# A change to a kernel

A Trainium2 kernel in raw Bass. Each change is traced through the code before it is run; then its result is given, and at the end why.

## The inputs

The reference program's inputs, by name, type and shape:

~~~text
L0_attn_x: float32 [4, 1024, 1024]
L0_attn_wq_w: float32 [1024, 1024]
L0_attn_wq_b: float32 [1024]
L0_attn_wk_w: float32 [1024, 256]
L0_attn_wk_b: float32 [256]
L0_attn_wv_w: float32 [1024, 256]
L0_attn_wv_b: float32 [256]
L0_attn_wo_w: float32 [1024, 1024]
L0_attn_wo_b: float32 [1024]
L0_ffn_router_w: float32 [4, 1024]
L0_ffn_A: float32 [4, 16, 1024]
L0_ffn_B: float32 [4, 1024, 16]
L0_c: float32 [4, 1024]
L0_wmod: float32 [1024, 6144]
~~~

## The kernel

This version passes the check below. Parts that the changes do not touch are left out, as marked.

~~~python
from contextlib import ExitStack
import concourse.bass as bass
from concourse import mybir
ALU = mybir.AluOpType
ACT = mybir.ActivationFunctionType
F32 = mybir.dt.float32
F32R = mybir.dt.float32r
BF16 = mybir.dt.bfloat16
AX_X = mybir.AxisListType.X
P = 128
EPS = 1e-5
GATE_FLOOR = 0.25
def is_int(i, value):
    return isinstance(i, int) and i == value
def adaln_block(nc, x, w_q, w_k, w_v, w_o, b_q, b_k, b_v, b_o, lora_in, lora_out, c_t, w_mod, ident_in, earlier_in, out):
    NTOK, D = x.shape
    NB = c_t.shape[2]
    S = NTOK // NB
    KT = D // P
    NKV = w_k.shape[1]
    HD = 32
    REP = D // NKV
    G = NKV // HD
    E = 4
    R = lora_out.shape[0] // E
    BLK = 512
# ... lines 27 to 29 left out
    NIT = NB * G
    q_hi_d = nc.dram_tensor("q_hi_d", (NIT, P, S), F32, kind="Internal").ap()
# ... lines 32 to 36 left out
    mod_raw_d = nc.dram_tensor("mod_raw_d", (4, NB, D), F32, kind="Internal").ap()
    mod_gate_d = nc.dram_tensor("mod_gate_d", (4, NB, D), F32, kind="Internal").ap()
    with ExitStack() as whole:
        def keep(name, shape, dt):
            return whole.enter_context(nc.sbuf_tensor(name, shape, dt))
        ident = keep("ident", [P, P], F32)
# ... lines 43 to 48 left out
def project(nc, x, w_q, w_k, w_v, b_q, b_k, b_v, c_t, w_mod, ident_in, ident,
            q_hi_d, q_lo_d, k_hi_d, k_lo_d, v_d, mod_raw_d, mod_gate_d):
    NTOK, D = x.shape
    NB = c_t.shape[2]
    KT = D // P
    NKV = w_k.shape[1]
    KVT = NKV // P
    HD = 32
    G = NKV // HD
    NW = D + 2 * NKV
    BLK = 512
    HALF = 256
# ... lines 61 to 67 left out
    OBANKS = 4
# ... lines 69 to 101 left out
    with ExitStack() as ctx:
        def sb(name, shape, dt):
            return ctx.enter_context(nc.sbuf_tensor(name, shape, dt))
        def sem(name):
            return ctx.enter_context(nc.semaphore(name))
# ... lines 107 to 128 left out
        eps = sb("eps", [P, 1], F32)
# ... lines 130 to 132 left out
        t_ps = ctx.enter_context(nc.psum_tensor("t_ps", [P, 2, 512], F32))
        o_ps = ctx.enter_context(nc.psum_tensor("o_ps", [P, OBANKS, 512], F32))
        m_ps = ctx.enter_context(nc.psum_tensor("m_ps", [P, 512], F32))
# ... lines 136 to 150 left out
        waited = sem("waited")
        ln_step = sem("ln_step")
# ... lines 153 to 156 left out
        o_ready = sem("o_ready")
        o_taken = sem("o_taken")
# ... lines 159 to 169 left out
        with nc.Block() as block:
            @block.sync
            def _(sp):
                def fetch(half):
                    if not is_int(half, 0):
                        sp.wait_ge(turned, half * KT)
                    sp.dma_start(xn[:, :, :], x[bass.ds(half * HALF, HALF), :].rearrange("(t p) d -> p t d", p=P))\
                      .then_inc(x_in, 16)
                sp.dma_start(cs[:, :, :], c_t).then_inc(small_in, 16)
                sp.dma_start(ident[:, :], ident_in).then_inc(small_in, 16)
                sp.dma_start(bias_qk[:, 0:QG], b_q).then_inc(small_in, 16)
                sp.dma_start(bias_qk[:, QG:QK], b_k).then_inc(small_in, 16)
                sp.dma_start(bias_v[:, :], b_v.partition_broadcast(P)).then_inc(small_in, 16)
                for ch in range(MOD_CHUNKS):
# ... lines 184 to 189 left out
                    sp.dma_start(stage[:, ch % SLOTS, :], w_mod_t[:, ch // 2, (ch % 2) * D:(ch % 2 + 1) * D])\
# ... lines 191 to 207 left out
                def do(i, b, par, evs, vec):
                    cols = slice(par * BLK, (par + 1) * BLK)
                    for ev in evs:
                        if ev == ("fetch", 0) and is_int(i, 0):
# ... lines 212 to 214 left out
                        elif ev[0] == "group" and ev[1] < QK:
# ... lines 216 to 224 left out
                            sp.dma_start(dst_hi[rows, cols], o_hi[:, g % 2, :].bitcast(F32)).then_inc(qk_out[g % 2], 16)
                            sp.wait_ge(o_lo_done, i * QK + (g + 1))
                            sp.dma_start(dst_lo[rows, cols], o_lo[:, g % 2, :].bitcast(F32)).then_inc(qk_out[g % 2], 16)
                        elif ev[0] == "group":
                            v = ev[1] - QK
                            sp.wait_ge(o_taken, i * NG + (ev[1] + 1))
# ... lines 231 to 233 left out
                        elif ev[0] == "rows":
                            if ev == ("rows", 0) and is_int(vec, 0):
                                sp.wait_ge(wkv_lo_done, KT)
                            sp.wait_ge(stage_used, vec * (2 * SLOTS) + (MOD_CHUNKS + ev[1] * SLOTS))
                            for s in range(SLOTS):
                                sp.dma_start(stage[:, s, :],
                                             w_mod_t[:, ev[1] * SLOTS + s, bass.ds(vec * D + 2 * D, D)])\
                                  .then_inc(stage_in[s], 16)
                        elif ev == ("mod", 1):
                            sp.wait_ge(row_ready, vec + 1)
                            for j in range(4):
                                src = slice(32 * j, 32 * j + 25, 8)
                                for d, t in ((mod_raw_d, mrow), (mod_gate_d, mgate)):
                                    dst = d.rearrange("v b n -> (v b) n")[bass.ds(vec * NB, NB),
# ... lines 248 to 253 left out
                sp.wait_ge(row_out, 16 * 8 * NB)
            @block.scalar
            def _(act):
                act.wait_ge(small_in, 80)
                nc.scalar.activation(ce[:, :, :], cs[:, :, :], ACT.Exp, scale=-1.0).then_inc(c_exp, 1)
                def weights(ch):
                    slot, kt = ch % SLOTS, ch % KT
                    act.wait_ge(stage_in[slot], w_count(ch))
                    cols = slice(0, D) if ch < KT else slice(D, NW)
                    nc.scalar.copy(w_hi[:, kt, cols], stage[:, slot, 0:cols.stop - cols.start])\
                      .then_inc(w_hi_done, 1)
                def do(i, b, par, evs, vec):
                    for ev in evs:
                        if ev[0] == "stats":
                            half = i * 2 + (2 + ev[1])
                            act.wait_ge(stats_done, half + 1)
                            nc.scalar.activation(std[:, :], mv[:, :, 1], ACT.Sqrt, bias=eps[:, 0:1])\
# ... lines 271 to 273 left out
                        elif ev[0] == "turn":
                            hf, kt = ev[1:]
                            tile = tile_at(i, hf, kt)
                            if kt == 0 and hf == 0 and not is_int(i, -1):
                                act.wait_ge(o_ready, i * NG)
                            act.wait_ge(h_ready, tile + 1)
                            nc.scalar.copy(h_hi[:, 1 - par, kt, hf * HALF:(hf + 1) * HALF], h_f[:, bank_at(i, hf, kt), :])\
                              .then_inc(h_hi_done, 1)
                        elif ev[0] == "group" and ev[1] < QK:
                            g = ev[1]
                            act.wait_ge(o_taken, i * NG + (g + 1))
                            act.wait_ge(qk_out[g % 2], i * (32 * QK // 2) + 32 * (g // 2))
                            nc.scalar.copy(o_hi[:, g % 2, :], o_f[:, g % 2, :]).then_inc(o_hi_done, 1)
# ... lines 287 to 289 left out
            def _(pool):
                def weights(ch):
                    slot, kt = ch % SLOTS, ch % KT
                    pool.wait_ge(w_hi_done, ch + 1)
                    nc.gpsimd.tensor_tensor(w_lo[:, kt, D:NW], stage[:, slot, 0:NW - D],
                                            w_hi[:, kt, D:NW].bitcast(F32),
                                            ALU.subtract).then_inc(wkv_lo_done, 1)
                def do(i, b, par, evs, vec):
                    for ev in evs:
                        if ev[0] == "turn":
                            hf, kt = ev[1:]
                            tile = tile_at(i, hf, kt)
                            cols = slice(hf * HALF, (hf + 1) * HALF)
                            pool.wait_ge(h_hi_done, tile + 1)
                            nc.gpsimd.tensor_tensor(h_lo[:, 1 - par, kt, cols], h_f[:, bank_at(i, hf, kt), :],
                                                    h_hi[:, 1 - par, kt, cols].bitcast(F32), ALU.subtract)\
# ... lines 306 to 308 left out
                        elif ev[0] == "group" and ev[1] < QK:
                            g = ev[1]
                            pool.wait_ge(o_hi_done, i * QK + (g + 1))
                            nc.gpsimd.tensor_tensor(o_lo[:, g % 2, :], o_f[:, g % 2, :],
                                                    o_hi[:, g % 2, :].bitcast(F32), ALU.subtract)\
# ... lines 314 to 317 left out
            def _(dve):
                nc.vector.memset(eps[:, :], EPS)
                dve.wait_ge(c_exp, 1)
                nc.vector.tensor_scalar(cr[:, :, :], ce[:, :, :], 1.0, None, ALU.add).then_inc(c_step, 1)
# ... lines 322 to 324 left out
                nc.vector.tensor_tensor(cr[:, :, :], cs[:, :, :], ce[:, :, :], ALU.mult).then_inc(c_step, 1)
                dve.wait_ge(c_step, 3)
                nc.vector.tensor_copy(c_rep[:, :, :].rearrange("p k (b r) -> p k b r", b=NB),
                                      cr[:, :, :].unsqueeze(3).broadcast_to([P, KT, NB, 8])).then_inc(c_done, 1)
                def do(i, b, par, evs, vec):
                    for ev in evs:
                        if ev[0] == "stats":
                            half = i * 2 + (2 + ev[1])
                            xs = normed(i, ev[1])
                            if not is_int(i, -1):
                                dve.wait_ge(x_in, half * 16)
                            else:
                                dve.wait_ge(x1_in if ev[1] else x_in, 16)
                            for t in range(HT):
                                for c in range(2):
                                    last = nc.vector.bn_stats(stats[:, t, c, :], xs[:, t, c * 512:(c + 1) * 512])
                            last.then_inc(ln_step, 1)
                            dve.wait_ge(ln_step, half * 2 + 1)
                            dve.sem_inc(waited, 1)
                            for t in range(HT):
                                last = nc.vector.bn_aggr(mv[:, t, :], stats[:, t, :, :].rearrange("p c s -> p (c s)"))
                            last.then_inc(stats_done, 1)
                        elif ev[0] == "norm":
                            half = i * 2 + (2 + ev[1])
                            dve.wait_ge(std_done, half + 1)
                            nc.vector.reciprocal(rstd[:, :], std[:, :]).then_inc(ln_step, 1)
                            dve.wait_ge(ln_step, half * 2 + 2)
                            for t in range(HT):
                                xs = normed(i, ev[1])[:, t, :]
                                last = nc.vector.tensor_scalar(xs, xs, mv[:, t, 0:1], rstd[:, t:t + 1],
                                                               ALU.subtract, ALU.mult)
                            last.then_inc(xn_ready, 1)
                        elif ev[0] == "shift":
# ... lines 358 to 360 left out
                            m = t_ps[:, 0, :].rearrange("p (c v j b r) -> p v j c b r", c=KT // 2, v=2, j=2, b=NB)
                            nc.vector.tensor_copy(shift[:, :, :].rearrange("p (j c) b -> p j c b", j=2),
                                                  m[:, 0, :, :, :, 0])
                            nc.vector.tensor_scalar(scale1[:, :, :].rearrange("p (j c) b -> p j c b", j=2),
                                                    m[:, 1, :, :, :, 0], 1.0, None, ALU.add).then_inc(mod_step, 1)
                            dve.wait_ge(mod_step, 3)
                        elif ev[0] == "w" and ev[1] < KT:
                            ch = ev[1]
                            dve.wait_ge(w_hi_done, ch + 1)
                            nc.vector.tensor_tensor(w_lo[:, ch, 0:D], stage[:, ch % SLOTS, :],
                                                    w_hi[:, ch, 0:D].bitcast(F32), ALU.subtract)\
                              .then_inc(wq_lo_done, 1)
                        elif ev[0] == "turn":
# ... lines 374 to 377 left out
                            if not (is_int(i, -1) and kt == 0):
                                dve.wait_ge(h_lo_done, tile - 1)
                            at = b + par
                            nc.vector.tensor_scalar(h_f[:, bank, :], t_ps[:, bank, 0:HALF],
                                                    scale1[:, kt, bass.ds(at, 1)], shift[:, kt, bass.ds(at, 1)],
                                                    ALU.mult, ALU.add).then_inc(h_ready, 1)
                        elif ev[0] == "group":
                            g = ev[1]
                            dve.wait_ge(o_ready, i * NG + (g + 1))
                            bank = (par * NG + g) % OBANKS
                            if g < QK:
                                if not (is_int(i, 0) and g < 2):
                                    dve.wait_ge(o_lo_done, i * QK + (g - 1))
                                nc.vector.tensor_scalar(o_f[:, g % 2, :], o_ps[:, bank, :], bias_qk[:, g:g + 1],
                                                        None, ALU.add).then_inc(o_taken, 1)
                            else:
                                v = g - QK
                                dve.wait_ge(v_out[v % 2], i * (16 * VG // 2) + 16 * (v // 2))
                                nc.vector.tensor_tensor(v_f[:, v % 2, :], o_ps[:, bank, 0:NKV], bias_v[:, :],
                                                        ALU.add).then_inc(o_taken, 1)
                        elif ev == ("mod", 1):
# ... lines 399 to 406 left out
                            nc.vector.scalar_tensor_tensor(mmax[:, :], mrow[:, :], 0.0, mmax[:, :], ALU.is_ge, ALU.mult)
                            nc.vector.scalar_tensor_tensor(mmin[:, :], mrow[:, :], 0.0, mmin[:, :], ALU.is_lt, ALU.mult)\
                              .then_inc(row_step, 1)
                            dve.wait_ge(row_step, vec * 3 + 3)
                            nc.vector.tensor_tensor(mgate[:, :], mmax[:, :], mmin[:, :], ALU.add).then_inc(row_ready, 1)
# ... lines 412 to 414 left out
            def _(pe):
                pe.wait_ge(c_done, 1)
                for kt in range(KT):
# ... lines 418 to 420 left out
                    for j in range(4):
                        last = nc.tensor.matmul(m_ps[32 * j:32 * j + 32, :], c_rep[:, kt, :],
                                                stage[:, (2 * kt + j // 2) % SLOTS, (j % 2) * 512:(j % 2 + 1) * 512],
                                                start=kt == 0, stop=kt == KT - 1)
                    last.then_inc(stage_used, 2)
                def first_groups(kt):
                    pe.wait_ge(h_lo_done, 2 * kt + 2)
                    pe.wait_ge(wq_lo_done, kt + 1)
                    for g in range(OBANKS):
                        for n, (h, w) in enumerate(((h_hi, w_hi), (h_hi, w_lo), (h_lo, w_hi))):
                            last = nc.tensor.matmul(o_ps[:, g, :], w[:, kt, g * P:(g + 1) * P], h[:, 0, kt, :],
                                                    start=kt == 0 and n == 0, stop=kt == KT - 1 and n == 2)
                        if kt == KT - 1:
                            last.then_inc(o_ready, 1)
                def do(i, b, par, evs, vec):
                    for ev in evs:
                        if ev[0] == "turn":
                            hf, kt = ev[1:]
                            half = i * 2 + (2 + hf)
                            tile = tile_at(i, hf, kt)
                            pe.wait_ge(xn_ready, half + 1)
                            if not (is_int(i, -1) and kt == 0):
                                pe.wait_ge(h_ready, tile - 1)
                            for t in range(HT):
                                last = nc.tensor.transpose(t_ps[:, bank_at(i, hf, kt), t * P:(t + 1) * P],
                                                           normed(i, hf)[:, t, kt * P:(kt + 1) * P], ident[:, :])
                            last.then_inc(turned, 1)
                        elif ev[0] == "shift":
                            pe.wait_ge(mod_step, 1)
                            for c in range(KT // 2):
                                last = nc.tensor.transpose(t_ps[:, 0, c * P:(c + 1) * P],
                                                           o_f[:, 0, c * P:(c + 1) * P], ident[:, :])
                            last.then_inc(mod_step, 1)
# ... lines 454 to 457 left out
                        elif ev[0] == "group" and is_int(i, 0) and ev[1] < OBANKS:
                            pass
                        elif ev[0] == "group":
# ... lines 461 to 463 left out
                            if is_int(i, 0) and g == QG:
                                pe.wait_ge(wkv_lo_done, KT)
                            pe.wait_ge(o_taken, i * NG + (g - OBANKS + 1))
                            bank = (par * NG + g) % OBANKS
                            for kt in range(KT):
                                for n, (h, w) in enumerate(((h_hi, w_hi), (h_hi, w_lo), (h_lo, w_hi))):
                                    begin, end = kt == 0 and n == 0, kt == KT - 1 and n == 2
                                    if g < QK:
                                        last = nc.tensor.matmul(o_ps[:, bank, :], w[:, kt, g * P:(g + 1) * P],
                                                                h[:, par, kt, :], start=begin, stop=end)
                                    else:
                                        v = g - QK
                                        last = nc.tensor.matmul(o_ps[:, bank, 0:NKV],
                                                                h[:, par, kt, v * P:(v + 1) * P],
                                                                w[:, kt, D + NKV:NW], start=begin, stop=end)
                            last.then_inc(o_ready, 1)
                        elif ev[0] == "mod":
                            part = ev[1]
                            if part == 0 and not (is_int(vec, 0)):
                                pe.wait_ge(row_ready, vec)
                            for s in range(SLOTS):
                                pe.wait_ge(stage_in[s], vec * 32 + (stage_base[s] + 16 * (part + 1)))
                                for j in range(4):
                                    last = nc.tensor.matmul(m_ps[32 * j:32 * j + 32, 0:HALF],
# ... lines 488 to 491 left out
                                last.then_inc(stage_used, 1)
# ... lines 493 to 495 left out
def attend(nc, w_o, ident, wo_hi, wo_lo, q_hi_d, q_lo_d, k_hi_d, k_lo_d, v_d, att_d):
    NIT, _, S = q_hi_d.shape
    HD = 32
    REP = P // HD
    KT = w_o.shape[0] // P
    D = w_o.shape[1]
    SCALE = float(HD) ** -0.5
    QW = 512
# ... lines 504 to 537 left out
    assert all(ring[e][0] == "s" for step in PLAN for _, e in step[1:])
    def exists(pair, e):
        if isinstance(pair, int):
# ... lines 541 to 546 left out
    def below(i, value):
        return isinstance(i, int) and i < value
    with ExitStack() as ctx:
        def sb(name, shape, dt):
            return ctx.enter_context(nc.sbuf_tensor(name, shape, dt))
        def ps(name, shape):
            return ctx.enter_context(nc.psum_tensor(name, shape, F32))
        def sem(name):
            return ctx.enter_context(nc.semaphore(name))
# ... lines 556 to 560 left out
        ones = sb("ones", [P, HD], F32)
# ... lines 562 to 581 left out
        consts = sem("consts")
# ... lines 583 to 612 left out
        with nc.Block() as block:
            @block.sync
            def _(sp):
# ... lines 616 to 637 left out
                for part in range(2):
                    ks = slice(part * KT // 2, (part + 1) * KT // 2)
                    sp.dma_start(p_t[:, ks, 0:D // QW, :],
# ... lines 641 to 643 left out
                def do(pair, slot, it):
# ... lines 645 to 647 left out
                    if slot % 2 == 0 and not is_int(it, NIT - 1):
                        load_k(it + 1, 1 - u)
                    if below(pair, NPAIR - QR + 1) or not isinstance(pair, int):
# ... lines 651 to 653 left out
                    if slot % 2 == 1 and not is_int(it, NIT - 1):
# ... lines 655 to 662 left out
            def _(pool):
                nc.gpsimd.memset(ones[:, :], 1.0)
                nc.gpsimd.memset(m_parts[:, :, :, :], 0.0)
                nc.gpsimd.tensor_copy(ident_b[:, :], ident[:, :]).then_inc(consts, 1)
                for k in range(KT):
                    pool.wait_ge(wo_hi_done, k + 1)
                    nc.gpsimd.tensor_tensor(wo_lo[:, k, :], p_t[:, k, 0:D // QW, :].rearrange("p j n -> p (j n)"),
                                            wo_hi[:, k, :].bitcast(F32), ALU.subtract).then_inc(wo_lo_done, 1)
                def do(pair, slot, it):
                    total = p_sum[:, slot % 2, :, :]
                    for kt in range(1, SUMMED):
# ... lines 674 to 681 left out
                        nc.gpsimd.tensor_tensor(total, before, p_t[:, kt, :, :], ALU.add).then_inc(sum_done, 1)
                pairs(pool, do)
            @block.scalar
            def _(act):
                def put(pair, slot, e):
# ... lines 687 to 694 left out
                    nc.scalar.copy(q_st[STACK:ROWS, slot, jj, :], s_ps[STACK:ROWS, e % 2, :]).then_inc(m_put, 1)
                for k in range(KT):
                    act.wait_ge(wo_in[k // (KT // 2)], 16)
                    nc.scalar.copy(wo_hi[:, k, :], p_t[:, k, 0:D // QW, :].rearrange("p j n -> p (j n)"))\
                      .then_inc(wo_hi_done, 1)
                start(put)
                def take_num(pair):
# ... lines 702 to 704 left out
                    nc.scalar.copy(num_sb[:, :], num_ps[:, :]).then_inc(num_taken, 1)
# ... lines 706 to 727 left out
            def _(dve):
                nc.vector.memset(k_st[STACK:ROWS, :, :].bitcast(F32), 1.0).then_inc(consts, 1)
                dve.wait_ge(consts, 2)
                def entry(pair, slot, e):
# ... lines 732 to 745 left out
                    nc.vector.tensor_scalar(part[0], mx[:, jj, :], -1.0, None, ALU.mult).then_inc(m_step, 1)
                    dve.wait_ge(m_step, base + 1)
                    nc.vector.scalar_tensor_tensor(rest1[:, :], mx[:, jj, :], -1.0, part[0], ALU.mult,
                                                   ALU.subtract).then_inc(m_step, 1)
# ... lines 750 to 752 left out
                    nc.vector.tensor_tensor(rest2[:, :], rest1[:, :], part[1], ALU.subtract).then_inc(m_step, 1)
# ... lines 754 to 756 left out
                def divide(pair, par, piece):
# ... lines 758 to 764 left out
                    elif piece == 2:
                        dve.wait_ge(rden_step, pair * 2 + 1)
                        nc.vector.transpose(rden[:, :], rden_c[:, :].unsqueeze(2).broadcast_to([P, QW // 32, 32]))\
                          .then_inc(rden_step, 1)
                    else:
# ... lines 770 to 773 left out
                        nc.vector.tensor_tensor(a_sb[:, par, :], num_sb[:, :], rden[:, :], ALU.mult)\
# ... lines 775 to 785 left out
            def _(pe):
                pe.wait_ge(consts, 2)
                def entry(pair, slot, e):
                    if not exists(pair, e):
                        return
                    if is_int(pair, NPAIR):
# ... lines 792 to 803 left out
                    if ring[e][0] == "s":
                        jj, t = ring[e][1:]
                        for n in range(NQW):
                            last = nc.tensor.matmul(s_ps[:, e % 2, n * QW:(n + 1) * QW],
# ... lines 808 to 810 left out
                        last.then_inc(s_ready, 1)
                    else:
                        jj = ring[e][1]
                        pe.wait_ge(m_made, pair * HEADS + (jj + 1))
                        for t in range(NKT):
                            last = nc.tensor.matmul(s_ps[:, e % 2, t * P:(t + 1) * P],
                                                    m_parts[:, jj % HEADS, t, :], ident_b[:, :], start=True, stop=True)
                        last.then_inc(m_ready, 1)
# ... lines 819 to 828 left out
                def add_num(pair, slot, s):
# ... lines 830 to 835 left out
                    for c in range(REP):
                        last = nc.tensor.matmul(num_ps[c * HD:(c + 1) * HD, :], v_sb[:, slot // 2, s, :],
                                                p_t[:, s, c, :], start=s == 0, stop=s == NKT - 1)
                    last.then_inc(num_done, 1)
                def add_den(pair, s):
                    if s == SUMMED and not below(pair, 1):
                        pe.wait_ge(den_taken, pair)
                    for c in range(REP):
                        last = nc.tensor.matmul(den_ps[c * HD:(c + 1) * HD, :], ones[:, :], p_t[:, s, c, :],
                                                start=s == SUMMED, stop=False)
                    last.then_inc(den_done, 1)
                def add_sum(pair, par):
                    pe.wait_ge(sum_done, pair * SUMS + SUMS)
                    for c in range(REP):
                        last = nc.tensor.matmul(den_ps[c * HD:(c + 1) * HD, :], ones[:, :], p_sum[:, par, c, :],
                                                start=False, stop=True)
                    last.then_inc(sum_used, 1)
# ... lines 853 to 874 left out
                add_sum(NPAIR - 1, 1)
def finish(nc, x, b_o, lora_in, lora_out, earlier_in, ident, wo_hi, wo_lo, att_d, mod_raw_d, mod_gate_d, out):
    NTOK, D = x.shape
    KT = D // P
    NB = mod_raw_d.shape[1]
    G = att_d.shape[0] // NB
    E = 4
    ER = lora_out.shape[0]
    R = ER // E
    LORA_SCALE = 4.0
# ... lines 885 to 891 stand in the diff
        def ps(name, shape):
            return ctx.enter_context(nc.psum_tensor(name, shape, F32))
# ... lines 894 to 909 stand in the diff
        a_lo = sb("a_lo", [P, 2, KT, P], F32R)
        x_sb = sb("x_sb", [P, 4, D], F32)
        x1 = sb("x1", [P, XR, D], F32)
        xn = sb("xn2", [P, D], F32)
        h_t = sb("h_t", [P, 2, KT, P], F32)
        stats = sb("stats2", [P, 2, 6], F32)
        mv = sb("mv2", [P, 2], F32)
        std = sb("std2", [P, 1], F32)
        rstd = sb("rstd2", [P, 1], F32)
        mid = sb("mid", [P, ER + E], F32)
        above = sb("above", [P, E, E], F32)
        tied = sb("tied", [P, E, E], F32)
        rank = sb("rank", [P, E], F32)
        top = sb("top", [P, 1], F32)
        low = sb("low", [P, E], F32)
        ex = sb("ex", [P, E], F32)
# ... lines 926 to 933 stand in the diff
        d_ps = ps("d_ps", [P, HW])
        MID_T = slice(P, 2 * P)
        bo_in = sem("bo_in")
# ... lines 937 to 944 stand in the diff
        mod_turned = sem("mod_turned")
        a_in = [sem(f"a_in{u}") for u in range(2)]
        x_in = [sem(f"x_in{u}") for u in range(4)]
# ... lines 948 to 953 stand in the diff
        std_done = sem("std2_done")
        xn_ready = sem("xn2_ready")
        waited = sem("waited2")
        waited_pe = sem("waited_pe")
        turned = sem("turned2")
        h_ready = sem("h2_ready")
        mid_ready = sem("mid_ready")
        r_step = sem("r_step")
        low_ready = sem("low_ready")
        ex_done = sem("ex_done")
# ... lines 964 to 969 stand in the diff
        def slots(eng, do):
            for t in range(TPB):
                do(t, 0, t)
            with eng.Fori(1, NB) as b:
                for t in range(TPB):
                    do(b * TPB + t, b, t)
            for t in range(LAG):
                do(NT + t, NB, t)
        LAG = 4
        def tile_of(slot, b, t, lag):
            if isinstance(slot, int) and not 0 <= slot - lag < NT:
                return None
            return slot - lag, (b if t >= lag else b - 1), (t - lag) % TPB
        def batch(table, b):
            return table[:, bass.ds(b, 1), :].rearrange("p b n -> p (b n)")
        with nc.Block() as block:
            @block.sync
            def _(sp):
                for u in range(XR):
# ... lines 989 to 995 stand in the diff
                              .then_inc(mod_in, 16)
                        for b in range(NB):
                            sp.dma_start(ga[:, b, :], mod_gate_d[0, b, :].partition_broadcast(P)).then_inc(ga_in, 16)
# ... lines 999 to 1007 stand in the diff
                    if now:
                        T, b, t = now
                        u = t % 2
                        if not (is_int(T, 0) or is_int(T, 1)):
                            sp.wait_ge(a_lo_done, T - 1)
                        src = att_d.rearrange("i p s -> (i p) s")[bass.ds(b * (G * P), G * P), t * P:(t + 1) * P]
                        sp.dma_start(a_f[:, u, :, :], src.rearrange("(k p) s -> p k s", p=P)).then_inc(a_in[u], 16)
                        if not (isinstance(T, int) and T < 4):
                            sp.wait_ge(x1_ready, T - 3)
                        sp.dma_start(x_sb[:, t % 4, :], x[bass.ds(T * P, P), :]).then_inc(x_in[t % 4], 16)
                def both(slot, b, t):
                    do(slot, b, t)
                    if isinstance(slot, int):
                        tables(slot)
                    old = tile_of(slot, b, t, LAG)
                    if old:
                        T, _, t = old
                        sp.wait_ge(y_ready, T * 2 + 2)
                        sp.dma_start(out[bass.ds(T * P, P), :], x1[:, t % XR, :]).then_inc(y_out[t % XR], 16)
                slots(sp, both)
                for u in range(XR):
                    sp.wait_ge(y_out[u], 16 * NT // XR + 16)
            @block.gpsimd
            def _(pool):
                def do(slot, b, t):
                    now = tile_of(slot, b, t, 0)
                    if now:
                        T, b, t = now
                        u = t % 2
                        pool.wait_ge(a_hi_done, T + 1)
                        nc.gpsimd.tensor_tensor(a_lo[:, u, :, :], a_f[:, u, :, :], a_hi[:, u, :, :].bitcast(F32),
                                                ALU.subtract).then_inc(a_lo_done, 1)
                    if is_int(slot, 2):
                        pool.wait_ge(lora_loaded, LORA_LOADS)
# ... lines 1042 to 1050 stand in the diff
                def do(slot, b, t):
                    now = tile_of(slot, b, t, 0)
                    if now:
                        T, _, tt = now
                        u = tt % 2
                        act.wait_ge(a_in[u], (T - u) * 8 + 16)
                        if not (is_int(T, 0) or is_int(T, 1)):
                            act.wait_ge(o_ready, T * 2 - 2)
                        nc.scalar.copy(a_hi[:, u, :, :], a_f[:, u, :, :]).then_inc(a_hi_done, 1)
                    now = tile_of(slot, b, t, 2)
                    if now:
                        act.wait_ge(var_done, now[0] + 1)
                        nc.scalar.activation(std[:, :], mv[:, 1:2], ACT.Sqrt, bias=eps[:, 0:1]).then_inc(std_done, 1)
                    now = tile_of(slot, b, t, 3)
# ... lines 1065 to 1067 left out
                    now = tile_of(slot, b, t, 2)
                    if now:
                        T, bb, tt = now
                        act.wait_ge(mod_ready, 1)
                        act.wait_ge(turned, T + 1)
                        for kt in range(KT):
                            last = nc.scalar.activation(h_t[:, tt % 2, kt, :], t_ps[:, kt * P:(kt + 1) * P],
                                                        ACT.Identity, bias=batch(shift2, bb)[:, kt:kt + 1],
                                                        scale=batch(scale2, bb)[:, kt:kt + 1])
                        last.then_inc(h_ready, 1)
                    now = tile_of(slot, b, t, 3)
# ... lines 1079 to 1098 stand in the diff
                                        1.0, None, ALU.add).then_inc(mod_ready, 1)
                dve.wait_ge(ga_in, 16 * NB)
                def do(slot, b, t):
                    now = tile_of(slot, b, t, 2)
                    if now:
# ... lines 1104 to 1112 stand in the diff
                        dve.wait_ge(x1_ready, T + 1)
                        for c in range(2):
                            last = nc.vector.bn_stats(stats[:, c, :], xs[:, c * HW:(c + 1) * HW])
                        last.then_inc(ln_step, 1)
                        dve.wait_ge(ln_step, T * 3 + 2)
                        dve.sem_inc(waited, 1)
                        nc.vector.bn_aggr(mv[:, :], stats[:, :, :].rearrange("p c s -> p (c s)")).then_inc(var_done, 1)
                        dve.wait_ge(std_done, T + 1)
                        nc.vector.reciprocal(rstd[:, :], std[:, :]).then_inc(ln_step, 1)
                        dve.wait_ge(ln_step, T * 3 + 3)
                        if not is_int(T, 0):
# ... lines 1124 to 1129 stand in the diff
                        at = [0]
                        if is_int(T, 0):
                            dve.wait_ge(lora_loaded, LORA_LOADS)
                        def step(ins):
                            at[0] += 1
                            ins.then_inc(r_step, 1)
                            dve.wait_ge(r_step, T * STEPS + at[0])
                        STEPS = 9
                        dve.wait_ge(mid_ready, T + 1)
                        step(nc.vector.tensor_copy(mid[:, :], g_ps[:, 0:ER + E]))
                        logit = mid[:, ER:ER + E]
                        rows = logit.unsqueeze(2).broadcast_to([P, E, E])
                        cols = logit.unsqueeze(1).broadcast_to([P, E, E])
                        nc.vector.tensor_tensor(above[:, :, :], cols, rows, ALU.is_gt)
                        nc.vector.tensor_tensor(tied[:, :, :], cols, rows, ALU.is_equal)
                        step(nc.vector.tensor_reduce(top[:, :], logit, AX_X, ALU.max))
                        nc.vector.tensor_scalar(low[:, :], logit, top[:, 0:1], None, ALU.subtract).then_inc(low_ready, 1)
                        step(nc.vector.tensor_tensor(tied[:, :, :], tied[:, :, :], earlier[:, :, :], ALU.mult))
                        step(nc.vector.tensor_tensor(above[:, :, :], above[:, :, :], tied[:, :, :], ALU.add))
                        step(nc.vector.tensor_reduce(rank[:, :], above[:, :, :], AX_X, ALU.add))
                    now = tile_of(slot, b, t, 4)
                    if now:
                        add(now, 0)
                    if mids:
                        dve.wait_ge(ex_done, T + 1)
                        step(nc.vector.scalar_tensor_tensor(wts[:, :], rank[:, :], 2.0, ex[:, :], ALU.is_lt, ALU.mult))
                        step(nc.vector.reduce_sum(total[:, :], wts[:, :], AX_X))
                        step(nc.vector.reciprocal(top[:, :], total[:, :]))
                        step(nc.vector.tensor_scalar(gate[:, :], wts[:, :], top[:, 0:1], None, ALU.mult))
# ... lines 1159 to 1168 stand in the diff
                    T, _, tt = now
                    cols = slice(half * HW, (half + 1) * HW)
                    dve.wait_ge(d_ready, T * 2 + (half + 1))
                    nc.vector.tensor_tensor(x1[:, tt % XR, cols], d_ps[:, :], x1[:, tt % XR, cols], ALU.add)\
                      .then_inc(y_ready, 1)
# ... lines 1174 to 1180 stand in the diff
                    u = tt % 2
# ... lines 1182 to 1205 stand in the diff
                        project_half(proj, 0)
                        if is_int(proj[0], 0):
                            pe.wait_ge(mod_in, 32)
                            for v in range(2):
                                last = nc.tensor.transpose(t_ps[:, v * P:v * P + NB * KT], mod_rows[:, v, :],
                                                           ident[0:NB * KT, 0:NB * KT])
                            last.then_inc(mod_turned, 1)
                    if mids:
                        T, _, tt = mids
                        if is_int(T, 0):
                            pe.wait_ge(lora_loaded, LORA_LOADS)
                        pe.wait_ge(h_ready, T + 1)
                        if not is_int(T, 0):
                            pe.wait_ge(gmid_taken, T)
                        for k in range(KT):
                            last = nc.tensor.matmul(g_ps[:, 0:P], h_t[:, tt % 2, k, :], down[:, k, :],
                                                    start=k == 0, stop=k == KT - 1)
                        last.then_inc(mid_ready, 1)
                    if add:
                        experts_half(add, 0)
                    if proj:
                        project_half(proj, 1)
                    if turn:
                        T = turn[0]
                        if is_int(T, 0):
                            pe.wait_ge(mod_ready, 1)
                        pe.wait_ge(xn_ready, T + 1)
                        if not is_int(T, 0):
                            pe.wait_ge(h_ready, T)
                        for k in range(KT):
                            last = nc.tensor.transpose(t_ps[:, k * P:(k + 1) * P], xn[:, k * P:(k + 1) * P], ident[:, :])
                        last.then_inc(turned, 1)
                    if mids:
# ... lines 1239 to 1245 stand in the diff
def kernel(L0_attn_x, L0_attn_wq_w, L0_attn_wq_b, L0_attn_wk_w, L0_attn_wk_b, L0_attn_wv_w, L0_attn_wv_b,
           L0_attn_wo_w, L0_attn_wo_b, L0_ffn_router_w, L0_ffn_A, L0_ffn_B, L0_c, L0_wmod):
    import numpy as np
    import concourse.bacc as bacc
    from concourse.bass_utils import run_bass_kernel_spmd
    def tiles(a):
        return np.ascontiguousarray(a.reshape(-1, P, a.shape[-1]).transpose(1, 0, 2))
    x = np.asarray(L0_attn_x)
    bsz, s, d = x.shape
    lora_a, router, lora_b = np.asarray(L0_ffn_A), np.asarray(L0_ffn_router_w), np.asarray(L0_ffn_B)
    e, r, _ = lora_a.shape
# ... lines 1257 to 1259 left out
    arrays = {
# ... lines 1261 to 1266 left out
        "b_o": np.asarray(L0_attn_wo_b).reshape(1, d),
        "lora_in": tiles(down),
        "lora_out": np.ascontiguousarray(lora_b.transpose(0, 2, 1).reshape(e * r, d)),
# ... lines 1270 to 1272 left out
        "earlier_in": np.ascontiguousarray(np.broadcast_to(np.tril(np.ones((e, e), np.float32), -1), (P, e, e))),
# ... lines 1274 to 1281 left out
~~~

## The check

Each version is built for the chip and then run in the instruction-level simulator with its race detector on. The run must end, and the outputs must be finite and agree with the reference within bounds. A version can fail by a data race, a semaphore race, a deadlock, NaN or inf, wrong values, a read of memory that it has not written, or a refusal by the build. The simulator fills memory that was never written with NaN and refuses most reads of bytes that still belong to an earlier tile.

## Change 1, to the kernel above

~~~diff
--- before.py
+++ after.py
@@ -885,7 +885,7 @@
     NT = NTOK // P
     TPB = NT // NB
     HW = 512
-    XR = 8
+    XR = 4
     with ExitStack() as ctx:
         def sb(name, shape, dt):
             return ctx.enter_context(nc.sbuf_tensor(name, shape, dt))
@@ -894,16 +894,16 @@
         def sem(name):
             return ctx.enter_context(nc.semaphore(name))
         ga = sb("ga", [P, NB, D], F32)
-        up = sb("up", [ER, NB, D], F32)
-        up_w = sb("up_w", [ER, D], F32)
+        up_w = sb("up_w", [2 * ER, D], F32)
+        up_hi = sb("up_hi", [2 * ER, NB, D], F32R)
+        up_lo = sb("up_lo", [2 * ER, NB, D], F32R)
+        up_f = sb("up_f", [2 * ER, D], F32)
         down = sb("down", [P, KT, P], F32)
         mod_rows = sb("mod_rows", [NB * KT, 2, P], F32)
         shift2 = sb("shift2", [P, NB, KT], F32)
         scale2 = sb("scale2", [P, NB, KT], F32)
         earlier = sb("earlier", [P, E, E], F32)
-        bo_f = sb("bo_f", [1, D], F32)
-        bo = sb("bo", [P, D], F32R)
-        ones = sb("ones2", [P, P], F32R)
+        bo = sb("bo", [P, D], F32)
         eps = sb("eps2", [P, 1], F32)
         a_f = sb("a_f", [P, 2, KT, P], F32)
         a_hi = sb("a_hi", [P, 2, KT, P], F32R)
@@ -926,8 +926,9 @@
         wts = sb("wts", [P, E], F32)
         total = sb("total", [P, 1], F32)
         gate = sb("gate", [P, E], F32)
-        gmid = sb("gmid", [P, ER], F32)
-        gmid_t = sb("gmid_t", [ER, 2, P], F32)
+        gmid = sb("gmid", [P, 2, ER], F32)
+        gmid_f = sb("gmid_f", [2 * ER, P], F32)
+        gmid_t = sb("gmid_t", [2 * ER, 2, P], F32R)
         o_ps = ps("o2_ps", [P, 2, D])
         t_ps = ps("t2_ps", [P, D])
         g_ps = ps("g_ps", [P, 512])
@@ -937,8 +938,7 @@
         mod_in = sem("mod_in")
         ga_in = sem("ga_in")
         lora_loaded = sem("lora_loaded")
-        LORA_LOADS = 16 * (3 + NB)
-        bo_ready = sem("bo_ready")
+        LORA_LOADS = 16 * (4 + NB)
         mod_ready = sem("mod_ready")
         up_step = sem("up_step")
         consts = sem("consts2")
@@ -948,6 +948,7 @@
         a_hi_done = sem("a_hi_done")
         a_lo_done = sem("a_lo_done")
         o_ready = sem("o2_ready")
+        o_taken = sem("o2_taken")
         x1_ready = sem("x1_ready")
         ln_step = sem("ln2_step")
         var_done = sem("var_done")
@@ -964,6 +965,7 @@
         gmid_ready = sem("gmid_ready")
         gmid_turned = sem("gmid_turned")
         gmid_taken = sem("gmid_taken")
+        gmid_lo_done = sem("gmid_lo_done")
         d_ready = sem("d_ready")
         y_ready = sem("y_ready")
         y_out = [sem(f"y_out{u}") for u in range(XR)]
@@ -989,7 +991,7 @@
                     sp.sem_inc(y_out[u], 16)
                 def tables(slot):
                     if slot == 0:
-                        sp.dma_start(bo_f[:, :], b_o).then_inc(bo_in, 16)
+                        sp.dma_start(bo[:, :], b_o[0, :].partition_broadcast(P)).then_inc(bo_in, 16)
                     if slot == 1:
                         for v in range(2):
                             sp.dma_start(mod_rows[:, v, :], mod_raw_d[1 + v].rearrange("b (k p) -> (b k) p", p=P))\
@@ -999,9 +1001,10 @@
                     if slot == 2:
                         sp.dma_start(down[:, :, :], lora_in).then_inc(lora_loaded, 16)
                         sp.dma_start(earlier[:, :, :], earlier_in).then_inc(lora_loaded, 16)
-                        sp.dma_start(up_w[:, :], lora_out).then_inc(lora_loaded, 16)
+                        for n in range(2):
+                            sp.dma_start(up_w[n * ER:(n + 1) * ER, :], lora_out).then_inc(lora_loaded, 16)
                         for b in range(NB):
-                            sp.dma_start(up[:, b, :], mod_gate_d[3, b, :].partition_broadcast(ER))\
+                            sp.dma_start(up_hi[:, b, :].bitcast(F32), mod_gate_d[3, b, :].partition_broadcast(2 * ER))\
                               .then_inc(lora_loaded, 16)
                 def do(slot, b, t):
                     now = tile_of(slot, b, t, 0)
@@ -1042,9 +1045,18 @@
                         nc.gpsimd.tensor_scalar(up_w[:, :], up_w[:, :], LORA_SCALE, None, ALU.mult)\
                           .then_inc(up_step, 1)
                         pool.wait_ge(up_step, 1)
-                        nc.gpsimd.tensor_tensor(up[:, :, :], up[:, :, :],
-                                                up_w[:, :].unsqueeze(1).broadcast_to([ER, NB, D]), ALU.mult)\
+                        nc.gpsimd.memset(up_lo[ER:2 * ER, :, :].bitcast(F32), 0.0).then_inc(up_step, 1)
+                        pool.wait_ge(up_step, 2)
+                    if isinstance(slot, int) and 2 <= slot < 2 + NB:
+                        bb = slot - 2
+                        nc.gpsimd.tensor_tensor(up_f[:, :], up_hi[:, bb, :].bitcast(F32), up_w[:, :], ALU.mult)\
                           .then_inc(up_step, 1)
+                        pool.wait_ge(up_step, 3 * bb + 3)
+                        nc.gpsimd.tensor_copy(up_hi[:, bb, :], up_f[:, :]).then_inc(up_step, 1)
+                        pool.wait_ge(up_step, 3 * bb + 4)
+                        nc.gpsimd.tensor_tensor(up_lo[0:ER, bb, :], up_f[0:ER, :], up_hi[0:ER, bb, :].bitcast(F32),
+                                                ALU.subtract).then_inc(up_step, 1)
+                        pool.wait_ge(up_step, 3 * bb + 5)
                 slots(pool, do)
             @block.scalar
             def _(act):
@@ -1079,20 +1091,16 @@
                     if now:
                         T, _, tt = now
                         act.wait_ge(gmid_turned, T + 1)
-                        nc.scalar.copy(gmid_t[:, tt % 2, :], g_ps[0:ER, MID_T]).then_inc(gmid_taken, 1)
+                        if not is_int(T, 0):
+                            act.wait_ge(gmid_lo_done, T)
+                        nc.scalar.copy(gmid_t[:, tt % 2, :], g_ps[:, MID_T])
+                        nc.scalar.copy(gmid_f[ER:2 * ER, :], g_ps[ER:2 * ER, MID_T]).then_inc(gmid_taken, 1)
                 act.wait_ge(consts, 1)
                 slots(act, do)
             @block.vector
             def _(dve):
-                nc.vector.memset(eps[:, :], EPS)
-                nc.vector.memset(ones[:, :].bitcast(F32), 1.0)
-                nc.vector.memset(bo[:, :].bitcast(F32), 0.0).then_inc(consts, 1)
-                dve.wait_ge(consts, 1)
+                nc.vector.memset(eps[:, :], EPS).then_inc(consts, 1)
                 dve.wait_ge(bo_in, 16)
-                nc.vector.tensor_copy(bo[0:1, :], bo_f[:, :]).then_inc(bo_ready, 1)
-                dve.wait_ge(bo_ready, 1)
-                nc.vector.tensor_tensor(bo[32:33, :], bo_f[:, :], bo[0:1, :].bitcast(F32), ALU.subtract)\
-                  .then_inc(bo_ready, 1)
                 dve.wait_ge(mod_turned, 1)
                 nc.vector.tensor_copy(shift2[:, :, :].rearrange("p b k -> p (b k)"), t_ps[:, 0:NB * KT])
                 nc.vector.tensor_scalar(scale2[:, :, :].rearrange("p b k -> p (b k)"), t_ps[:, P:P + NB * KT],
@@ -1104,9 +1112,11 @@
                         T, bb, tt = now
                         xs = x1[:, tt % XR, :]
                         if not (isinstance(T, int) and T < XR):
-                            dve.wait_ge(y_out[tt % XR], (T - tt) * (16 // XR) + 16)
+                            dve.wait_ge(y_out[tt % XR], (T - tt % XR) * (16 // XR) + 16)
                         dve.wait_ge(o_ready, T * 2 + 2)
-                        nc.vector.tensor_tensor(xs, o_ps[:, tt % 2, :], batch(ga, bb), ALU.mult).then_inc(ln_step, 1)
+                        nc.vector.tensor_tensor(xs, o_ps[:, tt % 2, :], bo[:, :], ALU.add).then_inc(o_taken, 1)
+                        dve.wait_ge(o_taken, T + 1)
+                        nc.vector.tensor_tensor(xs, xs, batch(ga, bb), ALU.mult).then_inc(ln_step, 1)
                         dve.wait_ge(ln_step, T * 3 + 1)
                         dve.wait_ge(x_in[tt % 4], (T - tt % 4) * 4 + 16)
                         nc.vector.tensor_tensor(xs, xs, x_sb[:, tt % 4, :], ALU.add).then_inc(x1_ready, 1)
@@ -1124,6 +1134,13 @@
                             dve.wait_ge(turned, T)
                         nc.vector.tensor_scalar(xn[:, :], xs, mv[:, 0:1], rstd[:, :], ALU.subtract, ALU.mult)\
                           .then_inc(xn_ready, 1)
+                    last_one = tile_of(slot, b, t, 4)
+                    if last_one:
+                        T, _, tt = last_one
+                        dve.wait_ge(gmid_taken, T + 1)
+                        nc.vector.tensor_tensor(gmid_t[ER:2 * ER, tt % 2, :], gmid_f[ER:2 * ER, :],
+                                                gmid_t[ER:2 * ER, tt % 2, :].bitcast(F32), ALU.subtract)\
+                          .then_inc(gmid_lo_done, 1)
                     mids = tile_of(slot, b, t, 3)
                     if mids:
                         T = mids[0]
@@ -1159,10 +1176,11 @@
                         assert at[0] == STEPS
                         if not is_int(T, 0):
                             dve.wait_ge(gmid_turned, T)
-                        nc.vector.tensor_tensor(gmid[:, :].rearrange("p (e r) -> p e r", e=E),
-                                                mid[:, 0:ER].rearrange("p (e r) -> p e r", e=E),
-                                                gate[:, :].unsqueeze(2).broadcast_to([P, E, R]), ALU.mult)\
-                          .then_inc(gmid_ready, 1)
+                        for n in range(2):
+                            last = nc.vector.tensor_tensor(gmid[:, n, :].rearrange("p (e r) -> p e r", e=E),
+                                                           mid[:, 0:ER].rearrange("p (e r) -> p e r", e=E),
+                                                           gate[:, :].unsqueeze(2).broadcast_to([P, E, R]), ALU.mult)
+                        last.then_inc(gmid_ready, 1)
                     if now:
                         add(now, 1)
                 def add(now, half):
@@ -1174,7 +1192,6 @@
                 slots(dve, do)
             @block.tensor
             def _(pe):
-                pe.wait_ge(bo_ready, 2)
                 def project_half(now, half):
                     T, _, tt = now
                     cols = slice(half * HW, (half + 1) * HW)
@@ -1182,24 +1199,28 @@
                     if half == 0:
                         pe.wait_ge(a_lo_done, T + 1)
                         if not (is_int(T, 0) or is_int(T, 1)):
-                            pe.wait_ge(x1_ready, T - 1)
+                            pe.wait_ge(o_taken, T - 1)
                     for k in range(KT):
                         for n, (a, w) in enumerate(((a_hi, wo_hi), (a_hi, wo_lo), (a_lo, wo_hi))):
-                            nc.tensor.matmul(o_ps[:, u, cols], a[:, u, k, :], w[:, k, cols],
-                                             start=(k == 0 and n == 0), stop=False)
-                    nc.tensor.matmul(o_ps[:, u, cols], ones[:, :], bo[:, cols], start=False, stop=True)\
-                      .then_inc(o_ready, 1)
+                            last = nc.tensor.matmul(o_ps[:, u, cols], a[:, u, k, :], w[:, k, cols],
+                                                    start=(k == 0 and n == 0), stop=(k == KT - 1 and n == 2))
+                    last.then_inc(o_ready, 1)
                 def experts_half(now, half):
                     T, bb, tt = now
                     if half == 0:
                         if is_int(T, 0):
-                            pe.wait_ge(up_step, 2)
-                        pe.wait_ge(gmid_taken, T + 1)
+                            pe.wait_ge(up_step, 5)
+                        if is_int(tt, TPB - 1) and isinstance(T, int):
+                            pe.wait_ge(up_step, 3 * NB + 2)
+                        pe.wait_ge(gmid_lo_done, T + 1)
                     if not (is_int(T, 0) and half == 0):
                         pe.wait_ge(y_ready, T * 2 + half)
                     pe.sem_inc(waited_pe, 1)
-                    nc.tensor.matmul(d_ps[:, :], gmid_t[:, tt % 2, :], batch(up, bb)[:, half * HW:(half + 1) * HW],
-                                     start=True, stop=True).then_inc(d_ready, 1)
+                    for n, table in enumerate((up_hi, up_lo)):
+                        last = nc.tensor.matmul(d_ps[:, :], gmid_t[:, tt % 2, :],
+                                                batch(table, bb)[:, half * HW:(half + 1) * HW],
+                                                start=n == 0, stop=n == 1)
+                    last.then_inc(d_ready, 1)
                 def do(slot, b, t):
                     proj, turn, mids, add = (tile_of(slot, b, t, lag) for lag in (1, 2, 3, 4))
                     if proj:
@@ -1239,7 +1260,8 @@
                         T = mids[0]
                         pe.wait_ge(mod_ready, 1)
                         pe.wait_ge(gmid_ready, T + 1)
-                        nc.tensor.transpose(g_ps[0:ER, MID_T], gmid[:, :], ident[:, :]).then_inc(gmid_turned, 1)
+                        nc.tensor.transpose(g_ps[:, MID_T], gmid[:, :, :].rearrange("p n r -> p (n r)"), ident[:, :])\
+                          .then_inc(gmid_turned, 1)
                     if add:
                         experts_half(add, 1)
                 slots(pe, do)
~~~

### Trace

1. The diff in order, all in `finish`.
 - `XR` 8→4: `x1` slots, `y_out` list, first increments, final waits.
 - `up` is replaced by `up_hi`, `up_lo` (F32R, 2·ER partitions) and `up_f`; `up_w` doubles its partitions.
 - `bo_f`, the F32R `bo` and `ones2` go; `bo` is [P, D] F32.
 - `gmid` becomes [P, 2, ER]; `gmid_f` is new; `gmid_t` becomes F32R [2·ER, 2, P].
 - `LORA_LOADS` becomes 16·(4+NB); `bo_ready` goes; `o_taken` and `gmid_lo_done` come.
 - SP: bias broadcast, two `up_w` loads, gate broadcast into `up_hi`.
 - Pool: memset of `up_lo`, then a split per batch in slots 2 to 1+NB.
 - ACT: two copies out of `g_ps`. DVE: bias add, `gmid_t` residue, doubled `gmid`.
 - PE: no bias matmul, o_taken wait, two expert matmuls, wider transpose.

2. Sizes. `down` has P columns and `mid` has ER+E, so ER is at most 124; the transpose writes all of `g_ps[:, MID_T]`, and its input is 2·ER columns. The transpose needs 2·ER = P for the output to be full, so ER = 64 and R = 16. All partition starts are then 0 or 64. SBUF: `x1` saves 4·D·4 = 16 KiB at D = 1024. With NB batches `up` costs 4·NB KiB and the new pair 8·NB KiB, a growth of 4·NB. `up_f` adds 4 KiB, `bo_f` removes 4, `ones2` removes 0.5, the `gmid` trio adds about 1.25. At NB = 4 this is near zero net growth; at NB = 8 it is about +16 KiB against an unprinted remainder. NB is bounded by `mod_rows` with NB·KT partitions, so NB ≤ 16; `c_rep` puts NB·8 columns into a 32-row output, so NB = 4. Net growth is 16 − 16 + 0.75 KiB. That closes space as near neutral.

3. Is `XR = 4` consistent with TPB? `LAG` is 4 and `tt % XR` uses tt inside a batch, so TPB must divide by 4. `x_sb` already uses `t % 4` under the same law. S is a multiple of 512 (QW = 512, BLK = 512), so TPB is a multiple of 4. `y_out[u]` begins at 16; tile T is stored in slot T % 4. Before x1 of T = 4: the wait is (4−0)·4+16 = 32, which is initial 16 plus the store of tile 0. T = 5, tt = 5 gives (5−1)·4+16 = 32, right. With TPB = 8, T = 8, tt = 0: 8·4+16 = 48, tiles 0 and 4. T = 13, tt = 5: (13−1)·4+16 = 64, tiles 1, 5, 9. The final wait 16·NT/4+16 is total stores plus the initial increment. Counts agree.

4. Does reuse with four slots deadlock? DVE in slot s handles tile s−2 for x1, then adds for tile s−4. x1 of T needs the store of T−4, whose y_ready is reached by `add(T−4)` in DVE slot T, while x1 of T is in slot T+2. That add precedes it by two slots. SP's store of T−4 sits in SP slot T, after the loads of tile T. Those loads wait `a_lo_done ≥ T−1` and `x1_ready ≥ T−3`; x1_ready T−3 means tile T−4, done in DVE slot T−2. No circle.

5. The bias add. `xs` is written from `o_ps` and `bo`, `o_taken` reaches T+1 and is waited on the same queue, then `xs*ga` increments `ln_step`, waited at T·3+1. ln_step keeps three increments a tile (mult, bn_stats, reciprocal). `bo` arrives by DMA and DVE waits `bo_in ≥ 16`. `b_o` is (1, d), so `b_o[0, :]` broadcasts properly. On the PE, `o_taken ≥ T−1` covers tile T−2, which used the same `u`. The values become (acc + b)·ga + x, as before.

6. Startup. `consts` reaches 1 with the eps memset; ACT waits 1. The PE no longer waits `bo_ready`; its first matmuls wait for a_lo_done, and ident comes from earlier phases. Is `wo_hi` still ordered? They were written in `attend`, a separate Block. DVE reads `eps` nowhere. The memset and later DVE work touch different bytes.

7. `up` tables. lora_loaded totals: down 16, earlier 16, `up_w` 32, gates 16·NB: 16·(4+NB), matching the constant. Pool in slot 2 waits for the whole sum, scales `up_w` (step 1), memsets `up_lo[64:128]` (2). For bb = 0: mult waits 3, copy 4, subtract 5. bb = 1 gives 6, 7, 8: `3*bb+3 = 6`. Last bb = 3 gives 14 = 3·NB+2. The pool slots 2..5 must be issued with integer slots: the first TPB are Python ints and `slots` passes ints 0..TPB−1, so TPB ≥ 6 is needed. With TPB = 4, slots 4 and 5 would be loop values and missing tables would leave the up_step wait unmet.

8. Which TPB holds? `tables(slot)` runs for ints only. In `project`, `HALF = 256`, BLK = 512 and `cols = slice(par*BLK, (par+1)*BLK)` address a row of length S with par at least 0 and 1 (`at = b + par`, `1 - par`). `h` alternates par, and `cols` runs to (par+1)·BLK within S. 
 - Two values of par with `at = b + par` mean two 512-token blocks per batch. S = 1024, TPB = 8, and slots 2 to 5 are all integers.

9. Who orders the later tables for the PE? Tile 0 waits `up_step ≥ 5`, batch 0 only. The wait for 14 requires `tt == 7` and an integer T. Integer expert tiles are 0 to 3 and the last four, so it fires only at NT−1. Could tile 8 (bb = 1, a loop slot) read `up_hi` early? Pool slot 5 ends with `pool.wait_ge(up_step, 14)`, and only then issues the a_lo subtraction of tile 6, which takes `a_lo_done` to 7. The PE waits `a_lo_done ≥ T+1` in `project_half`: tile 6 in PE slot 7, long before tile 8's experts in slot 12. The chain of waits orders all four tables.

10. `gmid_t`. ACT waits `gmid_turned ≥ T+1`, then writes all of `gmid_t[:, tt % 2]` and `gmid_f[64:128]`; only the second copy increments. The Trainium skill states ScalarE's queue as strict FIFO with non-reordered completion, so `gmid_taken` covers both. DVE waits T+1, subtracts hi from the full value in place at identical addresses, and raises `gmid_lo_done`, which the PE awaits. Both DVE inputs start at partition 64, so the quadrant hazard is absent.
 - Reuse of slot u by tile T: the PE reads for T−2 precede the transpose that raises `gmid_turned`, and matmuls complete in program order.
 - `gmid_f` is single, and ACT waits `gmid_lo_done ≥ T`, so tile T−1 is consumed.

11. Does that wait close a cycle? In slot T+3, DVE does x1 of T+1 (needs ACT's std, issued earlier in that ACT slot), then the residue of T−1 (needs ACT's slot T+2), then mids T. ACT's copy of T comes last in its slot. PE issues mids T after `gmid_taken ≥ T`, then experts T−1 after the residue. Every edge points back.

12. PSUM bank of `g_ps`. The mids matmul waits `gmid_taken ≥ T`, hence both ACT reads; DVE's copy follows `mid_ready`; the transpose follows `gmid_ready`. No two engines overlap. `d_ps` keeps its y_ready waits, and its pair of matmuls has start on n = 0 and stop on n = 1.

13. Values and operand types. Stacked rows give hi·up_hi + lo·up_hi, and `up_lo` adds hi·up_lo with zero upper rows: three product terms of the split. `up_lo` upper rows are set before use, and the lower rows per batch. F32R tiles used by the matmul come from F32R-output copies or subtractions, or hold exact zeros. Pool touches SBUF only.

14. Weighing: no fault survives. The riskiest access is the PE read of `up_hi`/`up_lo` for batches 1 and up, whose explicit wait comes only at the last tile; Pool's `wait_ge(up_step, 3 * bb + 5)` ahead of the a_lo work, with the PE's `a_lo_done` wait, closes it. The forecast is a pass, with the residual doubt in the omitted lines.

Verdict before the run: it passes the check (chance of passing: 84 in 100).

### Result

The version passed the check.

## Why change 1 passed

A near version failed with a data race:

~~~text
RaceCondition: Single-core race (core 0)
WRITE(x1) without proper synchronization with prior op READ(x1) that updates y_out3 to 128, but this WRITE only waited on y_out3 >= 112. The prior op is SDMA packets on HWDGE queue of SP (qSPDynamicHW) engines 0,1,2,3,4,5,6,7,8,9,10,11,12,13,14,15 (#873 on engine 0).
Prior Instruction I-10528 :  SP DMACopy wait:S[y_ready]>=R[SP_tmp_10525] out=[dt.float32@out_set:R[SP_tmp_10426][[1024, 128], [1, 1024]], R64[SP_bcreg1_lo:SP_bcreg1_hi]] in=[dt.float32@x1_set+3072:[[4096, 128], [1, 1024]], R64[SP_bcreg1_lo:SP_bcreg1_hi]] queue=qSPDynamicHW mode=Copy oob_is_err=True cce_op=AluOpType.bypass single_packet=False ant_dge_precooked=True  update:S[y_out3]+=16
[cut]
~~~

From that version to this one:

~~~diff
--- before.py
+++ after.py
@@ -1113,5 +1113,5 @@
                         xs = x1[:, tt % XR, :]
                         if not (isinstance(T, int) and T < XR):
-                            dve.wait_ge(y_out[tt % XR], (T - tt) * (16 // XR) + 16)
+                            dve.wait_ge(y_out[tt % XR], (T - tt % XR) * (16 // XR) + 16)
                         dve.wait_ge(o_ready, T * 2 + 2)
                         nc.vector.tensor_tensor(xs, o_ps[:, tt % 2, :], bo[:, :], ALU.add).then_inc(o_taken, 1)
~~~

The easiest break is the reuse of an `x1` slot. `XR` falls from 8 to 4, while a batch holds eight tiles, so `tt % XR` no longer equals `tt`. The rule, which comes from the code, is that tile T may write slot `tt % XR` only after the store of tile T−4 has finished reading it.

`y_out[u]` starts at 16 and gains 16 per store. Before tile 31 is written, slot 3 has stored tiles 3, 7, 11, 15, 19, 23 and 27, which makes 16 + 7·16 = 128. The new line gives (31 − 3)·4 + 16 = 128. The near version's `(T - tt)` gives (31 − 7)·4 + 16 = 112, which leaves out the store of tile 27.

The message shows those two numbers: a write of `x1` waited for `y_out3 >= 112`, but the store reading `x1_set+3072`, slot 3, raises it to 128. The prior read is named; that the write is tile 31's bias add is likely, from the arithmetic. With `XR = 8` the old `T - tt` was right, because `tt % 8` is `tt` there.

On a chip. No chip run of this version is shown, and a pass in the simulator leaves that open.

The trace in hindsight. The forecast was right. Step 3 decided it: it recounted the `y_out` waits at four slots, the very line in which the near version differs.

Step 2 is false in "the `gmid` trio adds about 1.25": `gmid` adds 0.25 KiB, `gmid_f` 0.5 and `gmid_t` nothing, so 0.75. Its "Net growth is 16 − 16 + 0.75 KiB" should end in 0.25 (16 + 4 − 4 − 0.5 + 0.75 − 16).

Step 10 is false in "strict FIFO with non-reordered completion": the skill page on PSUM states strict FIFO for ScalarE, and completion in program order only for matmuls.

Step 2's space total rested on left-out lines, and step 8 inferred eight tiles a batch; the pass settles that the build fits, and 112 against 128 agrees with eight.

To carry over. When a ring of buffers is made shorter than the loop's inner count, recompute every wait that reckons finished uses from the inner index: the slot number, here `tt % XR`, must be subtracted rather than `tt`.
